# A change to a kernel

A Trainium2 kernel in raw Bass. Each change is traced through the code before it is run; then its result is given, and at the end why.

## The inputs

The reference program's inputs, by name, type and shape:

~~~text
x: float32 [8, 256, 128]
cond_64: float32 [8, 64]
mask_BxS_bf1: bool [8, 256]
L0_cond_g_norm: float32 [128]
L0_cond_Wq: float32 [128, 1024]
L0_cond_Wkv: float32 [128, 128]
L0_cond_q_scale: float32 [64]
L0_cond_k_scale: float32 [64]
L0_cond_null_attn_bias: float32 [16]
L0_cond_w0: float32 [1, 128]
L0_cond_b0: float32 [128]
L0_cond_g0: float32 [128]
L0_cond_w1: float32 [128, 128]
L0_cond_b1: float32 [128]
L0_cond_g1: float32 [128]
L0_cond_w2: float32 [128, 16]
L0_cond_b2: float32 [16]
L0_cond_Wout: float32 [1024, 128]
L0_cond_g_out: float32 [128]
L0_ffn_clip_x: float32 [1]
L0_ffn_clip_down: float32 [1]
L0_ffn_w_gate: float32 [352, 128]
L0_ffn_w_up: float32 [352, 128]
L0_ffn_w_down: float32 [128, 352]
~~~

## The kernel

This version passes the check below. Parts that the changes do not touch are left out, as marked.

~~~python
from contextlib import ExitStack
import concourse.bass as bass
from concourse import mybir
F32 = mybir.dt.float32
F32R = mybir.dt.float32r
BF16 = mybir.dt.bfloat16
I8 = mybir.dt.int8
I32 = mybir.dt.int32
U8 = mybir.dt.uint8
U16 = mybir.dt.uint16
ALU = mybir.AluOpType
ACT = mybir.ActivationFunctionType
AX = mybir.AxisListType
P = 128
B, N, C = 8, 256, 128
H, D = 16, 64
HP = H // 2
I = 352
IT = -(-I // P)
IL = I - (IT - 1) * P
IR = P - IL
# ... lines 22 to 29 stand in the diff
EPS = 1e-5
QMAX = 127.0
ALL_KEYS = 0x0101
NEG = -1.0e38
KEYS1 = N + 2
# ... lines 35 to 40 left out
class Group:
    def __init__(self, at):
# ... lines 43 to 51 left out
        self.turned = at - 1 if 1 <= at <= GB * B else None
# ... lines 53 to 63 left out
def held(eng, sem, value, passed):
    eng.wait_ge(sem, value)
    eng.sem_inc(passed, 1)
LOOP = GB * B - 2
# ... lines 68 to 70 left out
def build(nc, x, cond, mask, g_norm, Wq, Wkv, q_scale, k_scale, null_bias, w0, b0, g0, w1, b1, g1, w2, b2,
          Wout, g_out, clip_x, clip_down, w_gate, w_up, w_down, out):
    table_dram = nc.dram_tensor("relative_table", [H, TABW], F32, kind="Internal")
    with ExitStack() as ctx:
        def sb(name, shape, dt=F32):
            return ctx.enter_context(nc.sbuf_tensor(name, shape, dt))
        def sem(name):
            return ctx.enter_context(nc.semaphore(name))
# ... lines 79 to 84 left out
        wrow = late[:, 0:3 * IT * P].rearrange("p (k t c) -> p k t c", k=3, t=IT)
        ident = sb("ident", [P, P])
        identb = sb("identb", [P, P], BF16)
        neghalf = sb("neghalf", [P, 16])
        X = sb("X", [P, 2 * B, C])
# ... lines 90 to 93 left out
        wout = sb("wout", [P, HP, C])
        gout = sb("gout", [P, 1])
        at = H * D + 4 * C + N
        rows, at = early[:, at:at + C], at + C
        factors, at = early[:, at:at + C], at + C
# ... lines 99 to 109 left out
        unull = sb("unull", [P, 2, C])
# ... lines 111 to 116 left out
        w1s = sb("w1s", [P, C])
# ... lines 118 to 124 left out
        wmax = sb("wmax", [P, 3, IT])
        wsc = sb("wsc", [P, 3, IT])
        winv = sb("winv", [P, 3, IT])
        wint = sb("wint", [P, 3, IT, P], I8)
        wintb = sb("wintb", [P, 3, IT, P], BF16)
# ... lines 130 to 136 stand in the diff
        xn = sb("xn", [P, 2, C])
        xTh = [sb(f"xTh{i}", [P, N], F32R) for i in range(2)]
        xTl = [sb(f"xTl{i}", [P, N], F32R) for i in range(2)]
        xTr = sb("xTr", [P, N])
        kv = sb("kv", [P, 2, 2 * D])
# ... lines 142 to 163 left out
        yn = sb("yn", [P, 2, C])
# ... lines 165 to 170 left out
        asc = sb("asc", [P, 2])
# ... lines 172 to 174 left out
        xq = spare_o[:, 0:words].bitcast(I8)
        xqb = spare_o[:, words:3 * words].bitcast(BF16)
        gate = spare_o[:, 3 * words:5 * words].rearrange("p (a n) -> p a n", a=2)
        hq = spare_o[:, 5 * words:(5 + IT) * words].bitcast(I8).rearrange("p (f n) -> p f n", f=IT)
        hqb = bias[:, :, :].rearrange("p h n -> p (h n)")[:, 0:2 * IT * words].bitcast(BF16)\
            .rearrange("p (f n) -> p f n", f=IT)
        table_load = sb("table_load", [P, 3])
        wsp = sb("wsp", [P, IT - 1 + LAST, 2])
        wst = sb("wst", [P, 2])
        sgu = sb("sgu", [P, IT - 1 + LAST, 2])
        wdp = sb("wdp", [P, LAST, C], BF16)
        spare = prob[:, :, :, :].rearrange("p a h k -> p (a h k)")
        hT = spare[:, 0:IT * B * N].rearrange("p (f n) -> p f n", f=IT)
        res = spare[:, IT * B * N:(IT + 1) * B * N].rearrange("p (t c) -> p t c", c=C)
# ... lines 189 to 195 stand in the diff
        bank = [two[:, i, :] for two in (front, back) for i in range(2)]
        bank += [psum(f"bank{i}", 1)[:, 0, :] for i in range(4, 8)]
        score_ps = bank[0:4]
        val_ps, q_ps, qT_ps, misc = bank[4:8]
        front_tails, back_tails = front[:, :, 3 * P:4 * P], back[:, :, 3 * P:4 * P]
        def halves(ps):
            return ps[:, 0:N].rearrange("p (t c) -> p t c", t=2)
        def y_turned(m):
            return front_tails if m < B - 2 else halves(qT_ps)
        def null_out(m):
# ... lines 206 to 213 stand in the diff
        ld_x0, ld_x, ld_kv, ld_wq, ld_keys, ld_mlp0, ld_g, ld_b1, ld_w2, ld_mask, ld_misc, ld_wout, ld_ffn = (
            sem(n) for n in ("ld_x0", "ld_x", "ld_kv", "ld_wq", "ld_keys", "ld_mlp0", "ld_g", "ld_b1", "ld_w2",
                             "ld_mask", "ld_misc", "ld_wout", "ld_ffn"))
        table_pad, table_out, stored = sem("table_pad"), sem("table_out"), sem("stored")
        ld_v, sel_ready, min_ready = sem("ld_v"), sem("sel_ready"), sem("min_ready")
        ld_bias = [sem(f"ld_bias{k}") for k in range(4)]
        consts = sem("consts")
        iota_done, pos_ready, rows_zero, ones_done = (sem(n) for n in (
            "iota_done", "pos_ready", "rows_zero", "ones_done"))
        wkv_ready, qks_ready = sem("wkv_ready"), sem("qks_ready")
        gcols_done, gcols_ready, keys_done, keys_ready = (sem(n) for n in (
            "gcols_done", "gcols_ready", "keys_done", "keys_ready"))
        mask_ready = sem("mask_ready")
        mlp_made, mlp_stat, mlp_aggr, mlp_eps, mlp_rstd, mlp_norm, mlp_t, mlp_a = (sem(n) for n in (
            "mlp_made", "mlp_stat", "mlp_aggr", "mlp_eps", "mlp_rstd", "mlp_norm", "mlp_t", "mlp_a"))
        table_ready = sem("table_ready")
        null_v, null_a = sem("null_v"), sem("null_a")
        null_column, null_zero = sem("null_column"), sem("null_zero")
        w_v, w_t, w_a = sem("w_v"), sem("w_t"), sem("w_a")
        ffn_w = sem("ffn_w")
        x_stat, x_aggr, x_eps, x_rstd, x_norm = (sem(n) for n in ("x_stat", "x_aggr", "x_eps", "x_rstd", "x_norm"))
        xT_done, xT_ready, xT_low, kv_done, kv_ready = (sem(n) for n in (
            "xT_done", "xT_ready", "xT_low", "kv_done", "kv_ready"))
        w_pad, unull_done, unull_ready, vnull_ready, sig_exp = (sem(n) for n in (
            "w_pad", "unull_done", "unull_ready", "vnull_ready", "sig_exp"))
        wq_high, wq_low, ld_w1 = sem("wq_high"), sem("wq_low"), sem("ld_w1")
        k_n2, k_clamp, k_rk, kz_ready, kT_done, kT_ready = (sem(n) for n in (
            "k_n2", "k_clamp", "k_rk", "kz_ready", "kT_done", "kT_ready"))
        q_done, q_sq, q_n2, q_clamp, q_rq, q_norm, qT_done, qT_ready = (sem(n) for n in (
            "q_done", "q_sq", "q_n2", "q_clamp", "q_rq", "q_norm", "qT_done", "qT_ready"))
        s_done, scored, exped, inverted, normed = (sem(n) for n in (
            "s_done", "scored", "exped", "inverted", "normed"))
        pT_done, pT_ready, o_done, oT_ready = (sem(n) for n in ("pT_done", "pT_ready", "o_done", "oT_ready"))
        pTe_ready = sem("pTe_ready")
# ... lines 248 to 266 stand in the diff
            return v.partition_broadcast(P)
        def col(v):
            return v.rearrange("(p a) -> p a", a=1)
        def line(v):
# ... lines 271 to 273 left out
        def _(sp):
            sp.dma_start(X[:, 0:2, :], x_dram[:, 0:2, :]).then_inc(ld_x0, 16)
            for dst, src in ((gcol[:, :], col(g_norm)), (wkv[:, :], Wkv)):
                sp.dma_start(dst, src).then_inc(ld_kv, 16)
            sp.dma_start(mask_u[:, :], mask.rearrange("(a b) n -> a (b n)", a=1)).then_inc(ld_mask, 16)
            sp.dma_start(wq[:, :], Wq).then_inc(ld_wq, 16)
            for dst, src in ((qs_row, line(q_scale)), (ks_row, line(k_scale)), (cond_row, line(cond[0])),
                             (null_row, line(null_bias))):
                sp.dma_start(dst, src).then_inc(ld_keys, 16)
            for dst, src in ((w2s[:, :], w2), (b2c[:, :], col(b2))):
                sp.dma_start(dst, src).then_inc(ld_w2, 16)
            sp.dma_start(X[:, 2:, :], x_dram[:, 2:, :]).then_inc(ld_x, 16)
            for dst, src in ((vcol[0:D, :], col(cond[1])), (vcol[D:P, :], col(cond[1]))):
                sp.dma_start(dst, src).then_inc(ld_v, 16)
            sp.dma_start(wout[:, :, :], Wout.rearrange("(k p) c -> p k c", p=P)).then_inc(ld_wout, 16)
            sp.wait_ge(table_ready, 1)
            sp.wait_ge(table_pad, 1)
            sp.dma_start(table_dram.ap(), table[:, :]).then_inc(table_out, 16)
            sp.wait_ge(table_out, 16)
            for k in range(4):
                for blk in range(2):
                    toeplitz = bass.AP(table_dram, 4 * k * TABW + blk * P, [[1, P], [TABW, 4], [1, P]])
                    sp.dma_start(bias[:, 4 * k:4 * k + 4, blk * (P + 1) + 1:(blk + 1) * (P + 1)], toeplitz)\
                      .then_inc(ld_bias[k], 16)
            for dst, src in ((gout[:, :], col(g_out)),
                             (clips[:, 0:1], row(clip_x)), (clips[:, 1:2], row(clip_down))):
                sp.dma_start(dst, src).then_inc(ld_misc, 16)
            sp.wait_ge(w_pad, 2)
            for dst, src in ((wrow[:, 0, 0:IT - 1, :], w_gate[0:(IT - 1) * P, :].rearrange("(t p) c -> p t c", p=P)),
                             (wrow[:, 1, 0:IT - 1, :], w_up[0:(IT - 1) * P, :].rearrange("(t p) c -> p t c", p=P)),
                             (wrow[0:IL, 0, IT - 1, :], w_gate[(IT - 1) * P:I, :]),
                             (wrow[0:IL, 1, IT - 1, :], w_up[(IT - 1) * P:I, :]),
                             (wrow[:, 2, :, :].rearrange("p t c -> p (t c)")[:, 0:I], w_down)):
                sp.dma_start(dst, src).then_inc(ld_ffn, 16)
            sp.wait_ge(wsp_ready, 1)
            for k in range(LAST):
                sp.dma_start(wsp[IL:P, IT - 1 + k, :], wst[IR * k:IR * k + IR, :]).then_inc(ld_scale, 16)
            sp.wait_ge(w_a, 3)
            sp.wait_ge(wdp_zero, 1)
            for k in range(LAST):
                sp.dma_start(wdp[IL:P, k, :], wT[IR * k:IR * k + IR, 2, IT - 1, :]).then_inc(ld_down, 16)
# ... lines 315 to 322 stand in the diff
            pool.memset(ident[:, :], 0.0).then_inc(consts, 1)
            pool.memset(neghalf[:, :], -0.5).then_inc(consts, 1)
            pool.iota(pos_i[:, :], pattern=[[1, N]], base=0, channel_multiplier=0).then_inc(iota_done, 1)
            pool.wait_ge(consts, 2)
            pool.affine_select(out=ident[:, :], in_=ident[:, :], compare_op=ALU.not_equal, fill=1.0, base=0,
# ... lines 328 to 335 left out
            pool.memset(wdp[:, :, :], 0.0).then_inc(wdp_zero, 1)
            def power(src, dst, n, width, before, clamped, done, eps):
                before()
                if eps:
                    pool.tensor_scalar(src, src, EPS, 1.0, ALU.add, ALU.mult).then_inc(clamped, 1)
# ... lines 341 to 343 left out
                pool.tensor_tensor(dst, src, neghalf[:, 0:width], ALU.pow).then_inc(done, 1)
# ... lines 345 to 367 left out
            pool.tensor_copy(bias[:, :, 0:1], nb.unsqueeze(2)).then_inc(null_column, 1)
# ... lines 369 to 371 left out
            def normalise(pair):
                held(pool, inverted, pair[0][0] // 2 + 1, pool_passed)
                for _, par, h in pair:
                    for t, cols in ((1, slice(0, KEYS1)), (0, slice(KEYS1, KEYS1 + KEYS0))):
                        pool.tensor_scalar(prob[:, par, h, cols], prob[:, par, h, cols], rrow[:, par, h, t:t + 1],
                                           1.0, ALU.mult, ALU.mult).then_inc(normed, 1)
            def group(s):
                if s.turned is not None:
                    normalise(heads(s.turned)[2:4])
# ... lines 381 to 390 left out
                if s.b == B - 1 and s.g == 0:
                    pool.wait_ge(n_done, s.b)
                    pool.memset(wrow[:, 0:2, IT - 1, :], 0.0).then_inc(w_pad, 1)
                    pool.memset(wrow[:, 2, IT - 1, IL:P], 0.0).then_inc(w_pad, 1)
# ... lines 395 to 400 left out
                y_power(B - 1)
            over_groups(group)
            ending()
            pool.wait_ge(f_v, 2)
# ... lines 405 to 416 stand in the diff
            for i, src in enumerate((w0[0], b0)):
                act.dma_start(rows[i:i + 1, :], line(src)).then_inc(ld_mlp0, 16)
            act.wait_ge(rows_zero, 2)
            for i, src in enumerate((g0, g1)):
# ... lines 421 to 423 left out
            def xT_evac(n, ps):
# ... lines 425 to 427 left out
                act.copy(halves(xTh[n % 2]), ps).then_inc(xT_ready, 1)
                act.copy(halves(xTr), ps[:, ::-1, ::-1]).then_inc(xT_ready, 1)
            def kv_evac(n, ps):
                act.wait_ge(kv_done, n + 1)
                act.copy(kv[:, :, :], ps).then_inc(kv_ready, 1)
            def v_copy(n):
# ... lines 434 to 436 left out
                act.copy(val[n % 2][:, :, :], kv[:, :, D:2 * D]).then_inc(v_ready, 1)
            def kT_evac(n, ps):
                act.wait_ge(kT_done, n + 1)
                act.copy(kT[n % 2][:, :].rearrange("p (b k) -> p b k", b=2)[:, :, 1:P + 1], ps).then_inc(kT_ready, 1)
            def yT_evac(m):
# ... lines 442 to 444 left out
                act.activation(halves(yT[:, m * N:m * N + N]), y_turned(m), ACT.Copy,
                               scale=gout[:, 0:1]).then_inc(yT_ready, 1)
            def q_square(c, ps):
                act.wait_ge(q_done, c + 1)
                act.wait_ge(q_n2, c) if c > 0 else None
                act.activation(sq[:, :, :], ps[:, :].rearrange("p (h d) -> p h d", d=D), ACT.Square).then_inc(q_sq, 1)
            def mlp_silu(layer):
                act.wait_ge(mlp_t, layer + 1)
                act.activation(hidT[:, :], bank[0][:, 0:N], ACT.Silu,
                               scale=gcols[:, layer:layer + 1]).then_inc(mlp_a, 1)
# ... lines 455 to 512 left out
            def group(s):
# ... lines 514 to 524 left out
                if s.turned is not None:
                    pT_evac(s.turned, 0)
                    pT_evac(s.turned, 1)
# ... lines 528 to 535 left out
                if s.turned is not None:
                    pT_evac(s.turned, 2)
                    pT_evac(s.turned, 3)
                if s.null is not None:
                    null_evac(s.null)
                if s.first and s.g == 1:
# ... lines 542 to 544 left out
                    for t in range(2):
                        act.activation(unull[0:2 * H, t, :], misc[0:2 * H, 0:C], ACT.Copy,
                                       scale=sel[0:2 * H, t:t + 1]).then_inc(unull_ready, 1)
                if s.first and s.g == 3:
                    act.wait_ge(ld_misc, 16 * 3)
                    act.activation(sig[:, :], clips[:, :], ACT.Exp, scale=-1.0).then_inc(sig_exp, 1)
            def ending():
# ... lines 552 to 561 left out
                for i in range(4):
                    exponent(heads(LOOP + 1)[i])
                yT_evac(B - 2)
                for i in range(4):
                    pT_evac(LOOP + 1, i)
# ... lines 567 to 582 stand in the diff
                at = scale_of(k, f)
                if (k, f) in MADE:
                    n = MADE.index((k, f))
                    if n > 1:
                        act.wait_ge(h_ready, n - 1)
                    act.activation(gate[:, n % 2, :], gate_ps[f][:, :], ACT.Silu,
                                   scale=sgu[:, at, 0:1]).then_inc(gate_ready, 1)
                else:
# ... lines 591 to 607 stand in the diff
                if t == 0:
                    pe.wait_ge(x_norm, 2 * (n + 1))
                product = pe.transpose(ps[:, t, :], xn[:, t, :], ident[:, :])
                if t == 1:
                    product.then_inc(xT_done, 1)
            def kv_make(n, t, ps):
                if t == 0:
                    pe.wait_ge(xT_ready, 2 * (n + 1))
                product = pe.matmul(ps[:, t, :], xTr[:, t * P:t * P + P], wkv[:, :], start=True, stop=True)
                if t == 1:
                    product.then_inc(kv_done, 1)
            def kT_make(n, t, ps):
                if t == 0:
                    pe.wait_ge(kz_ready, n + 1)
                product = pe.transpose(ps[:, t, :], kz[:, t, :], ident[:, :])
                if t == 1:
                    product.then_inc(kT_done, 1)
            def yT_make(m, t):
# ... lines 626 to 629 left out
                product = pe.transpose(y_turned(m)[:, t, :], yn[:, t, :], ident[:, :])
                if t == 1:
                    product.then_inc(yT_done, 1)
            def q_make(c, q, par, ps):
                pe.wait_ge(q_norm, c)
                for xx, ww in ((xTh, wqh), (xTh, wql), (xTl, wqh)):
                    last = pe.matmul(ps[:, :], xx[par][:, P * (q % 2):P * (q % 2) + P],
                                     ww[:, 512 * (q // 2):512 * (q // 2) + 512], start=xx is xTh and ww is wqh,
                                     stop=xx is xTl)
                last.then_inc(q_done, 1)
# ... lines 640 to 644 left out
            def qT_make(c):
# ... lines 646 to 648 left out
                for k in range(4):
                    head_pair = qn[:, 2 * k:2 * k + 2, :].rearrange("p a d -> p (a d)")
                    last = pe.transpose(qT_ps[:, k * P:k * P + P], head_pair, ident[:, :])
                last.then_inc(qT_done, 1)
            def keep_busy(count, ps):
                for _ in range(count):
                    pe.transpose(ps[:, 0:P], ident[:, :], ident[:, :])
            def mlp_turn(layer):
                pe.wait_ge(mlp_norm, 2 * (layer + 1))
                for t in range(2):
                    last = pe.transpose(bank[0][:, t * P:t * P + P], hidn[:, t, :], ident[:, :])
# ... lines 660 to 665 left out
            for t in range(2):
                last = pe.matmul(hid_ps[:, t, :], pos[:, t * P:t * P + P], rows[:, :], start=True, stop=True)
# ... lines 668 to 679 left out
            for t in range(2):
                pe.matmul(hid_ps[:, t, :], ident[:, 2:3].broadcast_to([P, P]), factors[:, :], start=True, stop=False,
                          skip_group_check=True)
                last = pe.matmul(hid_ps[:, t, :], hidT[:, t * P:t * P + P], w1s[:, :], start=False, stop=True,
                                 skip_group_check=True)
            last.then_inc(mlp_made, 1)
# ... lines 686 to 697 left out
            keep_busy(3, idle)
            pe.wait_ge(ld_w2, 16 * 2)
            pe.wait_ge(mlp_a, 2)
            pe.matmul(bank[1][0:H, 0:N], w2s[:, :], hidT[:, :], start=True, stop=True).then_inc(mlp_made, 1)
# ... lines 702 to 704 left out
            keep_busy(4, idle)
            pe.wait_ge(kv_ready, 1)
            pe.wait_ge(kz_ready, 1)
            pe.transpose(misc[:, 2 * P:3 * P], kz[:, 2, :], ident[:, :])
# ... lines 709 to 712 left out
            keep_busy(6, idle)
# ... lines 714 to 716 left out
            keep_busy(6, idle)
            def w_turn(k):
# ... lines 719 to 721 left out
                pe.wait_ge(w_v, 3 + k)
                if k > 1:
                    pe.wait_ge(w_a, k - 1)
                for t in range(IT):
# ... lines 726 to 735 stand in the diff
                pe.wait_ge(ld_wout, 16)
                for k in range(HP):
                    last = pe.matmul(misc[0:2 * H, 0:C], vnull[:, k, :], wout[:, k, :], start=k == 0,
                                     stop=k == HP - 1)
                last.then_inc(unull_done, 1)
            def null_weights(m):
                pe.transpose(null_out(m), prob[:, m % 2, :, :].rearrange("p h k -> p (h k)")[:, ::KEYS1],
                             ident[:, :]).then_inc(n_done, 1)
            def y_products(at, pair):
# ... lines 745 to 753 left out
                for t in range(2):
                    pe.matmul(y_out(t), oT[:, m % 2, k, t * P:t * P + P], wout[:, k, :], start=k + t == 0,
                              stop=False, skip_group_check=True)
            def y_null(m):
                pe.wait_ge(n_ready, m + 1)
                for t in range(2):
                    pe.matmul(y_out(t), pnT[:, :], unull[:, t, :], start=False, stop=True,
                              skip_group_check=True).then_inc(y_done, 1)
            def scores(s, pair, masked):
                g, par, h = heads(s.at)[2 * pair]
                banks = score_ps[2 * pair:2 * pair + 2]
# ... lines 765 to 772 left out
                for t, at, c0 in ((1, 0, 0), (0, KEYS1, P + 1)):
                    for a in range(2):
                        rows = slice(a * D, a * D + D)
                        product = pe.matmul(banks[a][:, at:at + KEYS1 - c0],
# ... lines 777 to 780 left out
            def values(at):
# ... lines 782 to 785 left out
                turned = pTe if at == LOOP else pT
                ps = q_ps if last_group else val_ps
                if at > 0 and not last_group:
                    pe.wait_ge(oT_ready, at)
                for pair in range(2):
# ... lines 791 to 794 left out
                    for blk, c0, c1, i0 in ((1, 0, N, 0), (0, N, N + P, P)):
                        for a in range(2):
                            last = pe.matmul(ps[a * D:a * D + D, pair * N + i0:pair * N + N], val[m % 2][:, blk, :],
                                             turned[:, 2 * pair + a, c0:c1], start=blk == 1, stop=blk == 0,
                                             skip_group_check=True)
# ... lines 800 to 818 left out
            def turn(s, i):
# ... lines 820 to 832 left out
                for k, c0 in enumerate((KEYS1 + 1, P + 2, 1)):
                    product = pe.transpose(bank[i][:, k * P:k * P + P], prob[:, par, h, c0:c0 + P], ident[:, :])
# ... lines 835 to 849 left out
            def ending(masked):
# ... lines 851 to 880 left out
                values(LOOP + 1)
                for at in (LOOP, LOOP + 1):
                    for pair in range(2):
                        y_products(at, pair)
# ... lines 885 to 891 stand in the diff
                    first_scores(s, masked)
                    values(s.summed)
                    second_scores(s, masked)
                else:
# ... lines 896 to 898 left out
                    if s.at == 0:
                        keep_busy(6, misc)
# ... lines 901 to 919 left out
                if s.turned is not None:
# ... lines 921 to 924 left out
                if s.turned is not None:
                    turn(s, 2)
                    turn(s, 3)
            def over_partitions(k):
                pe.wait_ge(f_v, 1 + 3 * k)
                pe.transpose(misc[:, 0:P], amax[:, k:k + 1].broadcast_to([P, P]), ident[:, :]).then_inc(spread, 1)
            def ffn():
                for t in range(2):
                    yT_make(B - 1, t)
# ... lines 934 to 949 stand in the diff
                                         stop=not packed, skip_group_check=True)
                        if packed:
                            last = pe.matmul(ps[IL:P, :], wT[:, a, f, IR * k:IR * k + IR],
# ... lines 953 to 983 stand in the diff
                ffn()
            with pe.Else():
                pe.wait_ge(mask_ready, 3)
                over_groups(lambda s: group(s, True))
# ... lines 988 to 990 left out
        def _(dve):
            def x_stats(n):
                for t in range(2):
                    dve.bn_stats(stat[:, t, :], X[:, 2 * n + t, :]).then_inc(x_stat, 1)
# ... lines 995 to 997 left out
            def x_normalise(n):
                dve.wait_ge(x_rstd, n + 1)
                dve.wait_ge(x_aggr, 2 * (n + 1))
                for t in range(2):
                    dve.tensor_scalar(xn[:, t, :], X[:, 2 * n + t, :], mv[:, t, 0:1], rstd[:, t:t + 1],
                                      ALU.subtract, ALU.mult).then_inc(x_norm, 1)
# ... lines 1004 to 1007 left out
            def k_norm2(n):
                dve.wait_ge(kv_ready, n + 1)
                for t in range(2):
                    dve.tensor_tensor_reduce(ksq[:, t, :], kv[:, t, 0:D], kv[:, t, 0:D], 1.0, 0.0,
                                             ALU.mult, ALU.add, kn2[:, t:t + 1]).then_inc(k_n2, 1)
            def k_scale_out(src, t):
                dst = kz[:, t, :].rearrange("p (a r) -> p a r", r=D)
                return dve.scalar_tensor_tensor(dst, src.unsqueeze(1).broadcast_to([P, 2, D]), rk[:, t:t + 1],
                                                qks.unsqueeze(1).broadcast_to([P, 2, D]), ALU.mult, ALU.mult)
            def k_normalise(n):
                dve.wait_ge(k_rk, n + 1)
                for t in range(2):
                    last = k_scale_out(kv[:, t, 0:D], t)
                last.then_inc(kz_ready, 1)
            def q_norm2(c, q):
                dve.wait_ge(q_sq, c + 1)
                dve.tensor_reduce(qn2[:, q, :], sq[:, :, :], AX.X, ALU.add).then_inc(q_n2, 1)
# ... lines 1025 to 1047 left out
            def split_low(half):
                cols = slice(512 * half, 512 * half + 512)
# ... lines 1050 to 1089 left out
            dve.tensor_scalar(table[:, P - 1:TABW], bank[1][0:H, 0:N], b2c[:, 0:1], None,
                              ALU.add).then_inc(table_ready, 1)
# ... lines 1092 to 1104 left out
            def ffn_weights(h):
                if h == 0:
                    dve.tensor_copy(identb[:, :], ident[:, :]).then_inc(ident_b, 1)
                    dve.wait_ge(ld_ffn, 16 * 5)
                    dve.tensor_reduce(wmax[:, 0:2, :], wrow[:, 0:2, :, :], AX.X, ALU.max,
                                      apply_absolute_value=True).then_inc(w_v, 1)
                if h == 1:
                    dve.tensor_reduce(wmax[:, 2, 0:1], wrow[:, 2, :, :].rearrange("p t c -> p (t c)"), AX.X, ALU.max,
                                      apply_absolute_value=True).then_inc(w_v, 1)
                    dve.wait_ge(w_v, 2)
                    dve.tensor_copy(wmax[:, 2, 1:IT], wmax[:, 2, 0:1].broadcast_to([P, IT - 1])).then_inc(ffn_w, 1)
                    dve.wait_ge(ffn_w, 1)
                    dve.tensor_scalar(wsc[:, :, :], wmax[:, :, :], 1.0 / QMAX, 1e-30, ALU.mult,
                                      ALU.max).then_inc(ffn_w, 1)
                    dve.wait_ge(ffn_w, 2)
                    dve.reciprocal(winv[:, :, :], wsc[:, :, :]).then_inc(ffn_w, 1)
                    dve.tensor_copy(wst[:, :], wsc[:, 0:2, IT - 1]).then_inc(wsp_ready, 1)
                    dve.tensor_copy(wsp[:, 0:IT - 1, :].rearrange("p f a -> p a f"),
                                    wsc[:, 0:2, 0:IT - 1]).then_inc(wsp_ready, 1)
                    dve.tensor_copy(wsp[0:IL, IT - 1:IT - 1 + LAST, :].rearrange("p f a -> p a f"),
                                    wsc[0:IL, 0:2, IT - 1:IT].broadcast_to([IL, 2, LAST])).then_inc(wsp_ready, 1)
                if h in (2, 3, 4):
                    k = h - 2
                    dve.wait_ge(ffn_w, 3)
                    dve.tensor_tensor(wint[:, k, :, :], wrow[:, k, :, :],
# ... lines 1130 to 1137 stand in the diff
                dve.wait_ge(o_done, at + 1)
                dve.tensor_copy(oT[:, m % 2, 2 * g:2 * g + 2, :].rearrange("p k n -> p (k n)"),
                                (q_ps if at == GB * B - 1 else val_ps)[:, :])\
                   .then_inc(oT_ready, 1)
            def score_pair(pair):
                for g, par, h in pair:
                    held(dve, s_done, g + 1, dve_passed)
                    ps = score_ps[h % 4]
                    for t, c0, w in ((1, 0, KEYS1), (0, KEYS1, KEYS0)):
                        dve.tensor_tensor_reduce(score[:, h % 4, c0:c0 + w], ps[:, c0:c0 + w], bias[:, h, 0:w],
                                                 -1.0, -3.0 * NEG, ALU.add, ALU.min,
# ... lines 1149 to 1160 left out
            def y_normalise(m):
                dve.wait_ge(y_rstd, m + 1)
                for t in range(2):
                    dve.tensor_scalar(yn[:, t, :], y_out(t), omv[:, t, 0:1], ors[:, t:t + 1],
                                      ALU.subtract, ALU.mult).then_inc(y_norm, 1)
            def yT_absmax(m):
                dve.wait_ge(yT_ready, m + 1)
                dve.tensor_reduce(ymax[:, m:m + 1], yT[:, m * N:m * N + N], AX.X, ALU.max,
                                  apply_absolute_value=True).then_inc(y_max, 1)
            def clip_scales():
                dve.wait_ge(sig_exp, 1)
                dve.tensor_scalar(sig[:, :], sig[:, :], 1.0, None, ALU.add).then_inc(sig_ready, 1)
                dve.wait_ge(sig_ready, 1)
                dve.reciprocal(sig[:, :], sig[:, :]).then_inc(sig_ready, 1)
            def last_normalise():
                _, par, h = heads(GB * B - 1)[3]
                dve.wait_ge(inverted, 2 * GB * B)
                for t, cols in ((1, slice(0, KEYS1)), (0, slice(KEYS1, KEYS1 + KEYS0))):
# ... lines 1179 to 1233 left out
            def ending():
# ... lines 1235 to 1265 left out
                dve.tensor_reduce(ymax[:, B - 1:B], ymax[:, 0:B - 1], AX.X, ALU.max).then_inc(y_max, 1)
# ... lines 1267 to 1270 left out
            dve.tensor_reduce(yraw[:, :], qT_ps[:, 0:N], AX.X, ALU.max, apply_absolute_value=True).then_inc(raw_max, 1)
            def scales(k):
                dve.wait_ge(sig_ready, 2)
                dve.wait_ge(spread, k + 1)
                dve.tensor_reduce(gmax[:, k:k + 1], misc[:, 0:P], AX.X, ALU.max).then_inc(g_max, 1)
                dve.wait_ge(g_max, k + 1)
                dve.scalar_tensor_tensor(asc[:, k:k + 1], sig[:, k:k + 1], 1.0 / QMAX, gmax[:, k:k + 1], ALU.mult,
                                         ALU.mult).then_inc(f_v, 1)
                dve.wait_ge(f_v, 2 + 3 * k)
                dve.reciprocal(ainv[:, k:k + 1], asc[:, k:k + 1]).then_inc(f_v, 1)
                dve.wait_ge(f_v, 3 + 3 * k)
            def h_absmax(k, f):
                if (k, f) in POOLED:
                    dve.wait_ge(last_done, POOLED.index((k, f)) + 1)
                else:
                    dve.wait_ge(h_ready, MADE.index((k, f)) + 1)
                n = ORDER[k, f]
                dve.tensor_reduce(hmax[:, n:n + 1], hT[:, f, 512 * k:512 * k + 512], AX.X, ALU.max,
                                  apply_absolute_value=True).then_inc(hmax_ready, 1)
            def h_make(k, f):
                n, at = MADE.index((k, f)), scale_of(k, f)
                dve.wait_ge(gate_ready, n + 1)
                dve.scalar_tensor_tensor(hT[:, f, 512 * k:512 * k + 512], up_ps[f][:, :], sgu[:, at, 1:2],
                                         gate[:, n % 2, :], ALU.mult, ALU.mult).then_inc(h_ready, 1)
# ... lines 1295 to 1297 left out
            dve.scalar_tensor_tensor(amax[:, 0:1], yraw[:, :], gabs[:, 0:1], ymax[:, B - 1:B], ALU.mult,
                                     ALU.max).then_inc(f_v, 1)
            scales(0)
            for n, k in enumerate((0, LAST, 1, 2)):
                cols = slice(512 * k, 512 * k + 512)
                if k == LAST:
                    dve.wait_ge(yT_ready, B)
                dve.tensor_scalar(xq[:, cols], yT[:, cols], ainv[:, 0:1], None, ALU.mult).then_inc(x8, 1)
                if k < 2:
# ... lines 1307 to 1321 stand in the diff
            dve.tensor_reduce(amax[:, 1:2], hmax[:, :], AX.X, ALU.max).then_inc(f_v, 1)
            scales(1)
            def h_quantise(k):
# ... lines 1325 to 1353 stand in the diff
        'L0_ffn_clip_down', 'L0_ffn_w_gate', 'L0_ffn_w_up', 'L0_ffn_w_down']
_OUTS = [((B, N, C), 'float32')]
def kernel(**inputs):
    import numpy as _np
# ... lines 1358 to 1366 left out
    for i, (shape, dtype) in enumerate(_OUTS):
# ... lines 1368 to 1373 left out
~~~

## The check

Each version is built for the chip and then run in the instruction-level simulator with its race detector on. The run must end, and the outputs must be finite and agree with the reference within bounds. A version can fail by a data race, a semaphore race, a deadlock, NaN or inf, wrong values, a read of memory that it has not written, or a refusal by the build. The simulator fills memory that was never written with NaN and refuses most reads of bytes that still belong to an earlier tile. The race detector takes semaphore waits and drains, with what follows from them, as order. Queue order serves between TensorE's matmuls and transposes, except in the row-tile case below; on another engine it does not order a compute instruction's write after an earlier compute instruction's read, whatever the distance. It also counts as data races, when nothing orders them, two engines on one PSUM bank and 32-partition quadrant, reads included; two matmuls from different row tiles of one tiling mode into one bank and quadrant; and two Pool instructions in which different Q7 cores both read or both write the same 16 partitions, the cores being counted from each operand's start partition. A wait on an engine's compute instruction covers its earlier compute instructions. Most reads of SBUF or PSUM bytes last written under another tensor's name are refused, padding included.

## Change 1, to the kernel above

~~~diff
--- before.py
+++ after.py
@@ -22,8 +22,11 @@
 LAST = 3
 TILES = [(k, f) for k in range(4) for f in range(IT) if (k, f) != (LAST, IT - 1)]
 ORDER = {tile: n for n, tile in enumerate(TILES)}
-POOLED = [(0, IT - 1), (1, IT - 1), (2, IT - 1), (LAST, 0)]
+POOLED = [(0, IT - 1), (1, IT - 1), (2, 1), (2, IT - 1), (LAST, 0)]
 MADE = [tile for tile in TILES if tile not in POOLED]
+CAST_POOL = [(0, IT - 1), (1, IT - 1), (2, IT - 1)]
+CAST_DVE = [(LAST, 0)]
+CAST_ACT = [tile for tile in TILES if tile not in CAST_POOL and tile not in CAST_DVE]
 def scale_of(k, f):
     return f if f < IT - 1 else f + k
 SCALE = 8.0
@@ -130,7 +133,6 @@
         wT = sb("wT", [P, 3, IT, P], BF16)
         clips = sb("clips", [P, 2])
         sig = sb("sig", [P, 2])
-        sdrow = sb("sdrow", [P, C])
         stat = sb("stat", [P, 2, 6])
         mv = sb("mv", [P, 2, 2])
         rstd = sb("rstd", [P, 2])
@@ -189,7 +191,8 @@
         hmax = sb("hmax", [P, len(TILES)])
         last_gate, last_up = (spare[:, IT * B * N + 1024 * a:IT * B * N + 1024 * (a + 1)]
                               .rearrange("p (a n) -> p a n", a=2) for a in range(2))
-        sds = sb("sds", [P, C])
+        sdc = sb("sdc", [P, 1])
+        downT = hT[:, 0, :].rearrange("p (k n) -> p k n", k=4)
         def psum(name, banks):
             return ctx.enter_context(nc.psum_tensor(name, [P, banks, 512], F32))
         front, back = psum("front", 2), psum("back", 2)
@@ -206,8 +209,9 @@
             return (bank[3][:, 3 * P:4 * P] if m < B - 1 else qT_ps[:, 0:P])[0:2 * H, :]
         def y_out(t):
             return misc[:, t * P:t * P + P]
-        gate_ps, up_ps, down_ps = bank[0:3], bank[3:6], bank[6:8]
-        last_down_ps = bank[2:6]
+        gate_ps, up_ps = bank[0:3], bank[3:6]
+        down_ps = [bank[i] for i in (6, 7, 0, 1)]
+        turned_ps = bank[2:6]
         q_ps0 = [bank[i] for i in (5, 2, 4, 5)]
         hid_ps = bank[1][:, 0:N].rearrange("p (t c) -> p t c", t=2)
         gcols_ps, keys_ps = qT_ps[:, 0:P], qT_ps[:, P:P + 2 * D + H]
@@ -248,19 +252,20 @@
         n_done, n_ready, y_done, y_stat, y_aggr, y_eps, y_rstd, y_norm, yT_done, yT_ready, y_max = (sem(n) for n in (
             "n_done", "n_ready", "y_done", "y_stat", "y_aggr", "y_eps", "y_rstd", "y_norm", "yT_done", "yT_ready",
             "y_max"))
-        f_v, spread, xq_ready, gu_done, gate_ready, h_ready, hmax_ready, hq_ready, down_done = (
+        f_v, spread, xq_ready, gu_done, gate_ready, h_ready, hmax_ready, down_done = (
             sem(n) for n in ("f_v", "spread", "xq_ready", "gu_done", "gate_ready", "h_ready", "hmax_ready",
-                             "hq_ready", "down_done"))
+                             "down_done"))
+        hq_act, hq_pool, hq_dve, sdc_ready, downT_ready, down_turned = (sem(n) for n in (
+            "hq_act", "hq_pool", "hq_dve", "sdc_ready", "downT_ready", "down_turned"))
         res_ready = [sem(f"res_ready{k}") for k in range(3)]
         res_last, sig_ready, last_normed = sem("res_last"), sem("sig_ready"), sem("last_normed")
-        xq_act, ld_scale, ld_down, wdp_zero, wsp_ready = (sem(n) for n in (
-            "xq_act", "ld_scale", "ld_down", "wdp_zero", "wsp_ready"))
-        res_tail = sem("res_tail")
+        xq_pool, ld_scale, ld_down, wdp_zero, wsp_ready = (sem(n) for n in (
+            "xq_pool", "ld_scale", "ld_down", "wdp_zero", "wsp_ready"))
         g_max, sgu_ready, raw_max = sem("g_max"), sem("sgu_ready"), sem("raw_max")
         ident_b, gabs_ready = sem("ident_b"), sem("gabs_ready")
         dve_passed, pool_passed = sem("dve_passed"), sem("pool_passed")
-        x8, h8, last_ready, last_done, scaled, v_ready = (sem(n) for n in (
-            "x8", "h8", "last_ready", "last_done", "scaled", "v_ready"))
+        x8, h8, last_ready, last_done, v_ready = (sem(n) for n in (
+            "x8", "h8", "last_ready", "last_done", "v_ready"))
         x_dram = x.rearrange("b (t p) c -> p (b t) c", p=P)
         out_dram = out.rearrange("b (t p) c -> p (b t) c", p=P)
         def row(v):
@@ -315,8 +320,9 @@
             for k in range(3):
                 sp.wait_ge(res_ready[k], 1)
                 sp.dma_start(out_dram[:, 4 * k:4 * k + 4, :], res[:, 4 * k:4 * k + 4, :]).then_inc(stored, 16)
-            sp.wait_ge(res_last, 1)
-            sp.dma_start(out_dram[:, 12:14, :], res[:, 12:14, :]).then_inc(stored, 16)
+            for half, t0 in enumerate((4 * LAST, 4 * LAST + 2)):
+                sp.wait_ge(res_last, half + 1)
+                sp.dma_start(out_dram[:, t0:t0 + 2, :], res[:, t0:t0 + 2, :]).then_inc(stored, 16)
             sp.wait_ge(stored, 16 * 5)
         @block.gpsimd
         def _(pool):
@@ -405,12 +411,18 @@
             pool.wait_ge(wsp_ready, 3)
             pool.wait_ge(ld_scale, 16 * LAST)
             pool.tensor_scalar(sgu[:, :, :], wsp[:, :, :], asc[:, 0:1], 1.0, ALU.mult, ALU.mult).then_inc(sgu_ready, 1)
+            def x_cast(k, done):
+                pool.wait_ge(x8, done)
+                pool.tensor_copy(xqb[:, 512 * k:512 * k + 512], xq[:, 512 * k:512 * k + 512]).then_inc(xq_pool, 1)
+            x_cast(LAST, 2)
+            x_cast(2, 4)
             for n, (k, f) in enumerate(POOLED):
                 pool.wait_ge(last_ready, 2 * (n + 1))
                 pool.tensor_tensor(hT[:, f, 512 * k:512 * k + 512], last_gate[:, n % 2, :], last_up[:, n % 2, :],
                                    ALU.mult).then_inc(last_done, 1)
-            pool.wait_ge(scaled, 2)
-            pool.tensor_tensor(res[:, 4:8, :], res[:, 4:8, :], X[:, 4:8, :], ALU.add).then_inc(res_ready[1], 1)
+            for k, f in CAST_POOL:
+                pool.wait_ge(h8, ORDER[k, f] + 1)
+                pool.tensor_copy(hqb[:, f, 512 * k:512 * k + 512], hq[:, f, 512 * k:512 * k + 512]).then_inc(hq_pool, 1)
         @block.scalar
         def _(act):
             act.wait_ge(rows_zero, 1)
@@ -567,16 +579,10 @@
                 null_evac(B - 1)
                 for k in range(3):
                     wT_evac(k)
-                act.wait_ge(w_t, 4)
-                act.copy(sdrow[:, :], score_ps[1][:, 0:C]).then_inc(w_a, 1)
             over_groups(group)
             ending()
             yT_evac(B - 1)
             act.activation(table_load[:, 2:3], neghalf[:, 0:1], ACT.Silu)
-            def x_cast(k, done):
-                act.wait_ge(x8, done)
-                act.copy(xqb[:, 512 * k:512 * k + 512], xq[:, 512 * k:512 * k + 512]).then_inc(xq_act, 1)
-            x_cast(LAST, 2)
             act.wait_ge(sgu_ready, 1)
             for k, f in TILES:
                 act.wait_ge(gu_done, ORDER[k, f] + 1)
@@ -591,17 +597,30 @@
                     n = POOLED.index((k, f))
                     if n > 1:
                         act.wait_ge(last_done, n - 1)
-                    if n == 0:
-                        x_cast(2, 4)
                     act.activation(last_gate[:, n % 2, :], gate_ps[f][:, :], ACT.Silu,
                                    scale=sgu[:, at, 0:1]).then_inc(last_ready, 1)
                     act.activation(last_up[:, n % 2, :], up_ps[f][:, :], ACT.Copy,
                                    scale=sgu[:, at, 1:2]).then_inc(last_ready, 1)
-            for n, (k, f) in enumerate(TILES):
-                act.wait_ge(h8, n + 1)
-                act.copy(hqb[:, f, 512 * k:512 * k + 512], hq[:, f, 512 * k:512 * k + 512]).then_inc(hq_ready, 1)
-            act.wait_ge(res_tail, 1)
-            act.dma_start(out_dram[:, 14:16, :], res[:, 14:16, :]).then_inc(stored, 16)
+            def h_cast(k, f):
+                act.wait_ge(h8, ORDER[k, f] + 1)
+                act.copy(hqb[:, f, 512 * k:512 * k + 512], hq[:, f, 512 * k:512 * k + 512]).then_inc(hq_act, 1)
+            def down_evac(k, half):
+                act.wait_ge(down_done, k + 1)
+                act.wait_ge(sdc_ready, 1)
+                cols = slice(0, 512) if half is None else slice(256 * half, 256 * half + 256)
+                act.activation(downT[:, k, cols], down_ps[k][:, cols], ACT.Copy, scale=sdc[:, 0:1]).then_inc(downT_ready, 1)
+            for f in range(IT - 1):
+                h_cast(0, f)
+            for f in range(IT - 1):
+                h_cast(1, f)
+            down_evac(0, None)
+            for f in range(IT - 1):
+                h_cast(2, f)
+            down_evac(1, None)
+            h_cast(LAST, 1)
+            down_evac(2, None)
+            for half in range(2):
+                down_evac(LAST, half)
         @block.tensor
         def _(pe):
             def xT_make(n, t, ps):
@@ -726,10 +745,6 @@
                     last = pe.matmul(score_ps[k % 2][:, t * P:t * P + P], wintb[:, k, t, :], identb[:, :],
                                      start=True, stop=True)
                 last.then_inc(w_t, 1)
-            def down_scale_turn():
-                pe.wait_ge(w_a, 2)
-                pe.wait_ge(w_v, 6)
-                pe.matmul(score_ps[1][:, 0:C], wrow[:, 2, 0, :], ident[:, :], start=True, stop=True).then_inc(w_t, 1)
             def null_output():
                 pe.wait_ge(xT_ready, 4)
                 pe.wait_ge(vnull_ready, 4)
@@ -885,7 +900,6 @@
                 y_null(s.null)
                 for k in range(3):
                     w_turn(k)
-                down_scale_turn()
                 keep_busy(8, q_ps)
             def group(s, masked):
                 if s.at == 2:
@@ -934,16 +948,16 @@
                 keep_busy(8, q_ps)
                 over_partitions(0)
                 keep_busy(12, q_ps)
-                pe.wait_ge(w_a, 4)
+                pe.wait_ge(w_a, 3)
                 for k, f in TILES:
                     if (k, f) in ((0, 0), (1, 0)):
                         pe.wait_ge(xq_ready, k + 1)
                     if (k, f) in ((0, IT - 1), (2, 0)):
-                        pe.wait_ge(xq_act, 1 if k == 0 else 2)
-                    if k and f == IT - 1:
-                        pe.wait_ge(last_ready, 2 * k)
+                        pe.wait_ge(xq_pool, 1 if k == 0 else 2)
+                    if k and (k - 1, f) in POOLED:
+                        pe.wait_ge(last_ready, 2 * (POOLED.index((k - 1, f)) + 1))
                     elif k:
-                        pe.wait_ge(h_ready, (k - 1) * (IT - 1) + f + 1)
+                        pe.wait_ge(h_ready, MADE.index((k - 1, f)) + 1)
                     packed = f == IT - 1
                     for a, ps in ((0, gate_ps[f]), (1, up_ps[f])):
                         last = pe.matmul(ps[:, :], wT[:, a, f, :], xqb[:, 512 * k:512 * k + 512], start=True,
@@ -953,31 +967,51 @@
                                              xqb[:, 512 * LAST:512 * LAST + 512], start=False, stop=True,
                                              skip_group_check=True)
                     last.then_inc(gu_done, 1)
+                for n in range(len(TILES) - 5, len(TILES)):
+                    keep_busy(4, bank[6])
+                    pe.wait_ge(hmax_ready, n)
                 over_partitions(1)
-                for k in range(3):
-                    pe.wait_ge(hq_ready, IT * (k + 1))
-                    if k > 1:
-                        pe.wait_ge(scaled, k - 1)
-                    for j in range(4):
-                        i0 = (4 * k + j) * P
-                        for f in range(IT):
-                            last = pe.matmul(down_ps[k % 2][:, j * P:j * P + P], hqb[:, f, i0:i0 + P], wT[:, 2, f, :],
-                                             start=f == 0, stop=f == IT - 1)
-                    last.then_inc(down_done, 1)
+                keep_busy(6, bank[6])
+                pe.wait_ge(h8, 1)
+                keep_busy(3, bank[6])
+                pe.wait_ge(h8, 2)
+                keep_busy(3, bank[6])
+                def cast_done(k, f):
+                    if (k, f) in CAST_POOL:
+                        pe.wait_ge(hq_pool, CAST_POOL.index((k, f)) + 1)
+                    elif (k, f) in CAST_DVE:
+                        pe.wait_ge(hq_dve, CAST_DVE.index((k, f)) + 1)
+                    else:
+                        pe.wait_ge(hq_act, CAST_ACT.index((k, f)) + 1)
+                def down_make(k):
+                    for f in range(IT):
+                        cast_done(k, f)
+                        product = pe.matmul(down_ps[k][:, :], wT[:, 2, f, :], hqb[:, f, 512 * k:512 * k + 512],
+                                            start=f == 0, stop=f == IT - 1)
+                    product.then_inc(down_done, 1)
+                def down_turn(k, j0, j1, ready):
+                    pe.wait_ge(downT_ready, ready)
+                    for j in range(j0, j1):
+                        product = pe.transpose(turned_ps[k][:, j * P:j * P + P], downT[:, k, j * P:j * P + P],
+                                               ident[:, :])
+                    product.then_inc(down_turned, 1)
+                down_make(0)
+                down_make(1)
+                down_turn(0, 0, 4, 1)
+                down_make(2)
                 pe.wait_ge(ld_down, 16 * LAST)
                 for k in range(LAST):
-                    for j in range(4):
-                        i0 = (4 * k + j) * P
-                        pe.matmul(last_down_ps[j][:, 0:P], hqb[:, IT - 1, i0:i0 + P], wdp[:, k, :],
-                                  start=k == 0, stop=False, skip_group_check=True)
+                    pe.matmul(down_ps[LAST][:, :], wdp[:, k, :], hqb[:, IT - 1, 512 * k:512 * k + 512],
+                              start=k == 0, stop=False)
+                down_turn(1, 0, 4, 2)
                 for f in range(IT - 1):
-                    pe.wait_ge(hq_ready, IT * LAST + f + 1)
-                    for j in range(4):
-                        i0 = (4 * LAST + j) * P
-                        product = pe.matmul(last_down_ps[j][:, 0:P], hqb[:, f, i0:i0 + P], wT[:, 2, f, :],
-                                            start=False, stop=f == IT - 2, skip_group_check=True)
-                        if f == IT - 2:
-                            product.then_inc(down_done, 1)
+                    cast_done(LAST, f)
+                    product = pe.matmul(down_ps[LAST][:, :], wT[:, 2, f, :], hqb[:, f, 512 * LAST:512 * LAST + 512],
+                                        start=False, stop=f == IT - 2)
+                product.then_inc(down_done, 1)
+                down_turn(2, 0, 4, 3)
+                for half in range(2):
+                    down_turn(LAST, 2 * half, 2 * half + 2, 4 + half)
             with pe.If(least == ALL_KEYS):
                 over_groups(lambda s: group(s, False))
                 ending(False)
@@ -1130,8 +1164,6 @@
                                       winv[:, k, :].unsqueeze(2).broadcast_to([P, IT, P]), ALU.mult).then_inc(ffn_w, 1)
                     dve.wait_ge(ffn_w, 4 + k)
                     dve.tensor_copy(wintb[:, k, :, :], wint[:, k, :, :]).then_inc(w_v, 1)
-                if h == 4:
-                    dve.tensor_copy(wrow[:, 2, 0, :], wsc[:, 2, 0:1].broadcast_to([P, P])).then_inc(w_v, 1)
             dve.wait_ge(null_column, 1)
             def oT_copy(at):
                 m, g = at // GB, at % GB
@@ -1307,15 +1339,21 @@
                     dve.wait_ge(x8, n + 1)
                     dve.tensor_copy(xqb[:, cols], xq[:, cols]).then_inc(xq_ready, 1)
             dve.wait_ge(sgu_ready, 1)
-            for k in range(LAST):
-                h_make(k, 0)
-                h_make(k, 1)
-                h_absmax(k, 0)
-                h_absmax(k, 1)
-                if k:
-                    h_absmax(k - 1, IT - 1)
+            h_make(0, 0)
+            h_make(0, 1)
+            h_absmax(0, 0)
+            h_absmax(0, 1)
+            h_make(1, 0)
+            h_make(1, 1)
+            h_absmax(1, 0)
+            h_absmax(1, 1)
+            h_absmax(0, IT - 1)
+            h_make(2, 0)
+            h_absmax(1, IT - 1)
+            h_absmax(2, 0)
+            h_absmax(2, 1)
+            h_absmax(2, IT - 1)
             h_make(LAST, 1)
-            h_absmax(LAST - 1, IT - 1)
             h_absmax(LAST, 1)
             h_absmax(LAST, 0)
             dve.wait_ge(hmax_ready, len(TILES))
@@ -1325,29 +1363,23 @@
                 for f in range(IT if k < LAST else IT - 1):
                     cols = slice(512 * k, 512 * k + 512)
                     dve.tensor_scalar(hq[:, f, cols], hT[:, f, cols], ainv[:, 1:2], None, ALU.mult).then_inc(h8, 1)
-            def down_scale(k):
-                dve.wait_ge(down_done, k + 1)
-                dve.tensor_tensor(res[:, 4 * k:4 * k + 4, :], down_ps[k % 2][:, :].rearrange("p (j c) -> p j c", j=4),
-                                  sds[:, :].unsqueeze(1).broadcast_to([P, 4, C]), ALU.mult).then_inc(scaled, 1)
-            def residual(t0, t1, done, passed):
-                dve.wait_ge(scaled, done)
-                dve.tensor_tensor(res[:, t0:t1, :], res[:, t0:t1, :], X[:, t0:t1, :], ALU.add).then_inc(passed, 1)
+            def residual(t0, t1, turned, passed):
+                dve.wait_ge(down_turned, turned)
+                n = t1 - t0
+                blocks = turned_ps[t0 // 4][:, t0 % 4 * P:(t0 % 4 + n) * P].rearrange("p (j c) -> p j c", j=n)
+                dve.tensor_tensor(res[:, t0:t1, :], blocks, X[:, t0:t1, :], ALU.add).then_inc(passed, 1)
             h_quantise(0)
-            dve.tensor_scalar(sds[:, :], sdrow[:, :], asc[:, 1:2], None, ALU.mult).then_inc(f_v, 1)
+            dve.tensor_scalar(sdc[:, :], wsc[:, 2, 0:1], asc[:, 1:2], None, ALU.mult).then_inc(sdc_ready, 1)
             h_quantise(1)
-            dve.wait_ge(f_v, 7)
             h_quantise(2)
-            down_scale(0)
             h_quantise(LAST)
-            residual(0, 4, 1, res_ready[0])
-            down_scale(1)
-            down_scale(2)
-            for j in range(4):
-                dve.wait_ge(down_done, 3 + j + 1)
-                dve.tensor_tensor(res[:, 12 + j, :], last_down_ps[j][:, 0:P], sds[:, :], ALU.mult).then_inc(scaled, 1)
-            residual(8, 12, 3, res_ready[2])
-            residual(12, 14, 5, res_last)
-            residual(14, 16, 7, res_tail)
+            for k, f in CAST_DVE:
+                dve.wait_ge(h8, ORDER[k, f] + 1)
+                dve.tensor_copy(hqb[:, f, 512 * k:512 * k + 512], hq[:, f, 512 * k:512 * k + 512]).then_inc(hq_dve, 1)
+            for k in range(LAST):
+                residual(4 * k, 4 * k + 4, k + 1, res_ready[k])
+            for half in range(2):
+                residual(4 * LAST + 2 * half, 4 * LAST + 2 * half + 2, 4 + half, res_last)
 _INS = ['x', 'cond_64', 'mask_BxS_bf1', 'L0_cond_g_norm', 'L0_cond_Wq', 'L0_cond_Wkv', 'L0_cond_q_scale',
         'L0_cond_k_scale', 'L0_cond_null_attn_bias', 'L0_cond_w0', 'L0_cond_b0', 'L0_cond_g0', 'L0_cond_w1',
         'L0_cond_b1', 'L0_cond_g1', 'L0_cond_w2', 'L0_cond_b2', 'L0_cond_Wout', 'L0_cond_g_out', 'L0_ffn_clip_x',
~~~

### Trace

1. The diff, hunk by hunk.
- POOLED gains (2,1) at index 2. CAST_POOL, CAST_DVE and CAST_ACT are new.
- `sdrow` and `sds` go. `sdc` [P,1] and `downT`, a view of `hT[:, 0, :]`, arrive.
- `down_ps` becomes banks 6, 7, 0, 1 and `turned_ps` becomes banks 2 to 5.
- Semaphores: `hq_act`, `hq_pool`, `hq_dve`, `sdc_ready`, `downT_ready`, `down_turned` and `xq_pool` are added. `scaled`, `res_tail`, `xq_act` and `hq_ready` go.
- SP stores both last halves on `res_last`.
- Pool takes two `x_cast` calls and three casts of `hq`, and loses its residual add.
- ACT loses the `sdrow` copy and `x_cast`, and gains `h_cast` and `down_evac`.
- PE loses `down_scale_turn`, gets new tile waits, fillers on bank 6, turned products and transposes.
- DVE loses the row of scales, reorders `h_make`/`h_absmax`, makes `sdc`, and adds residuals straight from PSUM.

2. Constants. IT is 3, IL is 96 and IR is 32. TILES has 11 entries. POOLED is (0,2), (1,2), (2,1), (2,2), (3,0); MADE is (0,0), (0,1), (1,0), (1,1), (2,0), (3,1). CAST_ACT is (0,0), (0,1), (1,0), (1,1), (2,0), (2,1), (3,1), which is the order of the `h_cast` calls.

3. Input casts. `x8` rises in the order 0, LAST, 1, 2, so `x_cast(LAST, 2)` and `x_cast(2, 4)` name the right increments. PE waits for `xq_pool` 1 at (0,2) and 2 at (2,0). Pool issues them after `sgu`, while DVE waits for `sgu_ready` only after its x8 loop, so no cycle forms. int8 to bf16 in SBUF needs no PSUM access from Pool.

4. Does PE overwrite a gate or up bank still being read? At (1,0), (1,1), (2,0), (2,1), (3,0) it waits for `h_ready` 1, 2, 3, 4, 5. At (1,2), (2,2), (3,1) it waits for `last_ready` 2, 4, 6. Each is the tile one k earlier in the same banks, and a product tile's `h_ready` follows its `gate_ready`. This closes.

5. Gate buffers and progress. ACT at (2,1), n=2, waits `last_done` 1; at (2,2) it waits 2; at (3,0) it waits 3. At (3,1), n=5, it waits `h_ready` 4, the last reader of `gate[:, 1]`. DVE takes `last_done` 1, makes (2,0), then takes `last_done` 2, 3, 4, makes (3,1), and ends with `last_done` 5. Nothing ACT needs comes later in DVE's list than what DVE waits for, so no deadlock appears here. There are 11 `hmax_ready` increments, and the PE waits of 6 to 10 are all reached.

6. The fillers write bank 6, which is `qT_ps`. Its late readers are ACT's `yT_evac(B - 1)` and DVE's `yraw` reduction. Both lie ahead of increments PE has already taken (`last_ready` 6 and `h_ready` 5), so those reads are finished. `over_partitions(1)` writes bank 7; DVE's `gmax` read of it lies ahead of `h8` 1, which PE awaits before `down_make`. The f_v counts are 4 for the second amax and 5 and 6 for its scales, so removing the seventh increment strands no wait.

7. Meaning of the new products. `wT[:, 2, f, :]` has features on partitions and channels in columns, so as stationary operand it gives [channel, token]. `wsc[:, 2, 0:1]` is one scale per channel because `wrow[:, 2]` holds `w_down` by channel row. `sdc` on the partitions of `down_ps` is therefore the right scale. A transpose of each 128-column block brings tokens back to partitions, tile 4k + j. The three `wdp` products for LAST use `hqb[:, 2, 512k:...]`, whose partitions 96 to 127 hold the packed features, and `wdp` is zero elsewhere. The values look right.

8. Is `hT` row f=0 still needed when `downT` overwrites it? `down_evac(k, ...)` follows `down_done` k+1. That follows the cast of (k,0), which follows DVE's `h8` for that tile, the last read of `hT[:, 0]` for that k. For LAST the cast is on DVE and PE waits for `hq_dve` 1. Closed. `res` overlays `last_gate`/`last_up`; DVE has taken `last_done` 5 before any residual, so Pool has finished reading.

9. Banks 2 to 5 and 0 to 1 under the new names. Their tile readers are ACT, covered by `hq_act`, and DVE's (3,1) read of bank 4, covered by `h8`. `down_make` touches 6, 7 and 0, and the products for LAST then touch 1, one bank per k, so `down_evac(k)` reads a bank PE has finished with. The `stored` total is 3 + 2 = 5 DMAs, matching `16 * 5`.

10. The last k is split in halves. PE runs `down_turn(LAST, 2 * half, 2 * half + 2, 4 + half)`. Half 0 waits for `downT_ready` 4, writes columns 0 to 255 of `turned_ps[3]`, which is bank 5, and raises `down_turned` to 4. Half 1 waits for `downT_ready` 5 and writes columns 256 to 511 of the same bank 5. On DVE, `residual(12, 14, 4, res_last)` waits for `down_turned` 4 and reads `turned_ps[12 // 4]`, which is bank 5, columns 0 to 255, all 128 partitions.

11. Does anything keep PE's half 1 apart from that DVE read? PE's second wait is on ACT's `down_evac(LAST, 1)`, whose own waits are `down_done` 4 and `sdc_ready` 1. DVE raised `sdc_ready` long before, and no later DVE increment is in that chain. In the other direction, DVE asks only for 4, and half 1 is what raises it to 5. The two are unordered both ways. The columns are disjoint, but the Trainium skill's PSUM page says two engines on one bank and quadrant collide even at disjoint columns, and that guarding must be by bank × quadrant.

12. The earlier k do not share this: banks 2, 3 and 4 get all four transposes before one increment, and DVE reads each once. ACT's halves of `down_evac(LAST)` read bank 1, which PE has finished with.

13. Forecast. Values, counts and progress hold in the printed lines. The one fault is the transposes of tiles 14 and 15 into bank 5 against DVE's read of tiles 12 and 13 from bank 5, with no wait between them. The missing order exists on every schedule, so the race detector should report a PSUM bank conflict.

Verdict before the run: it fails with a data race (chance of passing: 4 in 100).

### Result

The version failed with a data race.

~~~text
PsumBankConflict: PSUM bank conflict (core 0): DVE READ(bank5) and the earlier PE WRITE(bank5) both use PSUM bank 5, partitions 0-31, and nothing orders them: the earlier instruction is PE instruction #1522 and engine DVE is only synchronized with PE instructions through #1520.
Prior Instruction I-4326 :  PE Matmult out=[dt.float32@bank5_set+384:[[512, 128], [1, 128]]] in=[dt.float32@ident_set:[[128, 128], [1, 128]], dt.float32@prob_set+1920:[[16512, 128], [1, 128]]] start_tensor_calc=True stop_tensor_calc=True is_transpose=True tile_size=(128, 128) tile_position=(0, 0)  update:S[down_turned]++1
Current Instruction I-8002 : DVE TensorTensor wait:S[down_turned]>=4 out=[dt.float32@prob_set+7680:[[16512, 128], [1, 256]]] in=[dt.float32@bank5_set:[[512, 128], [1, 256]], dt.float32@X_set+1536:[[2048, 128], [1, 256]]] op=AluOpType.add  update:S[res_last]++1
~~~

## Trying a fix

Steps 10 and 11 found this: the bank5 write at column 384, with `down_turned`++1, is the second half's last transpose, and the DVE add waiting for 4 is `residual(12, 14, ...)`. The repair must separate them; a free bank for the second half keeps the pipelining.

~~~diff
--- before.py
+++ after.py
@@ -212,5 +212,5 @@
         gate_ps, up_ps = bank[0:3], bank[3:6]
         down_ps = [bank[i] for i in (6, 7, 0, 1)]
-        turned_ps = bank[2:6]
+        turned_ps = bank[2:7]
         q_ps0 = [bank[i] for i in (5, 2, 4, 5)]
         hid_ps = bank[1][:, 0:N].rearrange("p (t c) -> p t c", t=2)
@@ -993,5 +993,5 @@
                     pe.wait_ge(downT_ready, ready)
                     for j in range(j0, j1):
-                        product = pe.transpose(turned_ps[k][:, j * P:j * P + P], downT[:, k, j * P:j * P + P],
+                        product = pe.transpose(turned_ps[k + j0 // 2][:, j * P:j * P + P], downT[:, k, j * P:j * P + P],
                                                ident[:, :])
                     product.then_inc(down_turned, 1)
@@ -1367,5 +1367,5 @@
                 dve.wait_ge(down_turned, turned)
                 n = t1 - t0
-                blocks = turned_ps[t0 // 4][:, t0 % 4 * P:(t0 % 4 + n) * P].rearrange("p (j c) -> p j c", j=n)
+                blocks = turned_ps[t0 // 4 + t0 % 4 // 2][:, t0 % 4 * P:(t0 % 4 + n) * P].rearrange("p (j c) -> p j c", j=n)
                 dve.tensor_tensor(res[:, t0:t1, :], blocks, X[:, t0:t1, :], ALU.add).then_inc(passed, 1)
             h_quantise(0)
~~~

Tiles 14 and 15 now go through bank 6, while DVE reads tiles 12 and 13 from bank 5. Bank 6 last held `down_ps[0]`, whose ACT read ended before `downT_ready` 1, which PE has already awaited. Both index formulas give 0, 1, 2, 3 and then 4, and no count or allocation changes. The remaining risk is a second fault in lines left out or one that the first conflict hid. Chance of passing: 90 in 100.

The patched version passed the check.

The pass confirms that the conflict on bank 5 is gone and that no second fault stood behind it in the simulator; the patched version was not run on a chip. The patch cures the fault: tiles 14 and 15 get a bank of their own, with no wait or count added. The early start of `residual(12, 14, ...)` and the rest of the change are kept.

## Why change 1 failed

The deciding rule is that TensorE's writes and VectorE's reads must be kept apart by PSUM bank and 32-partition quadrant, whatever the columns. It comes from the check's statement and from the Trainium skill's PSUM page.

Before the change, each of the last four blocks had its own bank in `last_down_ps`, `bank[2:6]`, and its own increment of `down_done`, so DVE read a bank that PE had finished with.

A chip would be harmed when the two overlap: the PSUM page gives `PSUM_COLLISION` for this pair and says that colliding readers mostly get wrong data.

The trace in hindsight. The forecast was right. Steps 10 and 11 decided it. Step 10 holds, and the message confirms the missing order that step 11 concluded. One clause of step 11 is too wide: DVE increments later than `sdc_ready` are in that chain, since `down_done` 4 also follows `hq_dve` 1 and, through `hq_act`, the last `h8`. Both come before the residuals in DVE's list, so they do not order the read of bank 5 before PE's half 1, and the conclusion stands.
The patched version keeps the casts, tile waits and fillers, so its pass supports steps 3 to 9 in the simulator only. The lines left out, such as those in `yT_make`, were not needed for the fault.

To carry over. When one result is split into halves with separate semaphore counts so that a reader may start early, check that the halves lie in different PSUM banks or different 32-partition quadrants, or that a wait orders the early read and the later write, since disjoint columns of one bank and quadrant do not separate TensorE's write from VectorE's read.
